# A change to a kernel

A Trainium2 kernel in Tile for eight cores. Each change is traced through the code before it is run; then its result is given, and at the end why.

## The inputs

From the reference program:

~~~python
kernel_name = 'mk_prb_d1_jaxref_r8_db2e30'
~~~

The reference program's inputs, by name, type and shape, before any split over the cores:

~~~text
L0_attn_x: bfloat16 [32, 256, 128]
L0_attn_ln1_g: bfloat16 [128]
L0_attn_ln1_b: bfloat16 [128]
L0_attn_ln2_g: bfloat16 [128]
L0_attn_ln2_b: bfloat16 [128]
L0_attn_rms_in_w: bfloat16 [128]
L0_attn_Wq: bfloat16 [128, 128]
L0_attn_Wk: bfloat16 [128, 128]
L0_attn_Wv: bfloat16 [128, 256]
L0_attn_conv_q_w: bfloat16 [128, 4]
L0_attn_conv_k_w: bfloat16 [128, 4]
L0_attn_conv_v_w: bfloat16 [256, 4]
L0_attn_Wa: bfloat16 [128, 4]
L0_attn_dt_bias: bfloat16 [4]
L0_attn_A_log: bfloat16 [4]
L0_attn_Wb: bfloat16 [128, 4]
L0_attn_Wg: bfloat16 [128, 256]
L0_attn_o_norm_w: bfloat16 [64]
L0_attn_Wo: bfloat16 [256, 128]
L0_attn_W2: bfloat16 [128, 128]
L0_attn_b2: bfloat16 [128]
L0_ffn_shared_up: bfloat16 [2, 64, 128]
L0_ffn_shared_down: bfloat16 [2, 128, 64]
L0_ffn_routed_up: bfloat16 [16, 64, 128]
L0_ffn_routed_down: bfloat16 [16, 128, 64]
L0_ffn_router_w: bfloat16 [16, 128]
~~~

## The kernel

This version passes the check below. Parts that the changes do not touch are left out, as marked.

~~~python
import numpy as np
import ml_dtypes
import concourse.bass as bass
import concourse.tile as tile
from concourse import mybir
from concourse.replica_groups import get_cc_xor_peer_info
BF = mybir.dt.bfloat16
F32 = mybir.dt.float32
I32 = mybir.dt.int32
ALU = mybir.AluOpType
ACT = mybir.ActivationFunctionType
AX = mybir.AxisListType
PSUM = bass.MemoryType.PSUM
DRAM = bass.MemoryType.DRAM
LEVELS = (1, 2, 4, 8, 16, 32)
def input_shard_spec():
    return {"L0_attn_x": (("core_a", "core_b", "hbm"), None, None)}
def _consts():
    p = np.arange(128)
    q = np.arange(128)
    parts = {}
    parts["ident"] = np.eye(128)
    same = (p[:, None] // 64) == (q[None, :] // 64)
    parts["msj"] = same & (p[:, None] > q[None, :])
    parts["mcum"] = same & (p[:, None] <= q[None, :])
    i64 = np.arange(64)
    parts["mle"] = (p[:, None] % 64) <= i64[None, :]
    parts["neg"] = np.where(same & (q[None, :] >= p[:, None]), 0.0, -30000.0)
    parts["i64"] = (p[:, None] % 64) == i64[None, :]
    parts["i32"] = (p[:, None] % 32) == np.arange(32)[None, :]
    parts["chunk"] = (p[:, None] // 64) == np.arange(2)[None, :]
    lv = []
    for m in LEVELS:
        blk = np.arange(32) // m
        i = p % 64
        ok = ((i[:, None] // (2 * m)) == blk[None, :]) & ((i[:, None] % (2 * m)) >= m)
        diag = i[:, None] == (blk * 2 * m + np.arange(32) % m)[None, :]
        lv.append(np.where(ok, -1.0, 0.0) + diag)
    parts["lmask"] = np.concatenate(lv, 1)
    offs, cols, o = {}, [], 0
# ... lines 41 to 45 left out
def kernel(tc, ins, outs):
    import contextlib
    nc = tc.nc
    V, S, G, T, SY = nc.vector, nc.scalar, nc.gpsimd, nc.tensor, nc.sync
    carr, coff = _consts()
    cdram = nc.inline_tensor(carr, name="own_consts")
    low = np.tile((15 - np.arange(16)).astype(np.int32)[None, :], (128, 1))
    ldram = nc.inline_tensor(low, name="own_low")
    edram = nc.inline_tensor(np.tile(np.eye(128), (1, 8)).astype(ml_dtypes.bfloat16), name="own_eye")
    I = {k[3:]: v for k, v in ins.items()}
    NT = 8
    HV = (0, 1)
    es = contextlib.ExitStack()
    with es:
        cp = es.enter_context(tc.tile_pool(name="cp", bufs=1))
        dr = es.enter_context(tc.tile_pool(name="dr", bufs=1, space=DRAM))
        pp = [es.enter_context(tc.tile_pool(name="pp%d" % f, bufs=2, space=PSUM)) for f in HV]
        px = [es.enter_context(tc.tile_pool(name="px%d" % f, bufs=1, space=PSUM)) for f in HV]
        pf = es.enter_context(tc.tile_pool(name="pf", bufs=2, space=PSUM))
        def sb(shape, dt=BF, name=None, tag=None):
            return cp.tile(shape, dt, name=name, tag=tag or name)
        def two(shape, dt=BF, name=None):
            return [sb(shape, dt, name=name + str(f)) for f in HV]
        def dps(f, dt=F32, n=512):
            return pp[f].tile([128, n], dt, name="dps%d" % f, tag="dps%d" % f)
        def xps(f):
            return px[f].tile([128, 512], F32, name="xps%d" % f, tag="xps%d" % f)
        def fps(dt=F32, n=512):
            return pf.tile([128, n], dt, name="fps", tag="fps")
        def rsqrt(v, y, tmp, out=None):
            V.tensor_scalar(y.bitcast(I32), v.bitcast(I32), 1, None, ALU.logical_shift_right)
            V.tensor_scalar(y.bitcast(I32), y.bitcast(I32), -1.0, float(0x5F3759DF), ALU.mult, ALU.add)
            for it in range(2):
                V.tensor_tensor(tmp, y, y, ALU.mult)
                V.scalar_tensor_tensor(tmp, tmp, -0.5, v, ALU.mult, ALU.mult)
                V.scalar_tensor_tensor(y if out is None or it == 0 else out, tmp, 1.5, y, ALU.add, ALU.mult)
# ... lines 82 to 89 left out
        S.dma_start(out=cst[:], in_=cdram[:, :])
        C = {k: cst[:, o:o + n] for k, (o, n) in coff.items()}
        ident = C["ident"]
        def row_bcast(src, n, name, eng, dt=BF):
            t = sb([128, n], dt, name=name)
            eng.dma_start(out=t[:], in_=src[:].unsqueeze(0).to_broadcast([128, n]))
            return t
        g4 = sb([128, 4, 128], name="g4")
        SY.dma_start(out=g4[:], in_=I["attn_ln1_g"][:].unsqueeze(0).unsqueeze(0).to_broadcast([128, 4, 128]))
        b4 = sb([128, 4, 128], name="b4")
        S.dma_start(out=b4[:], in_=I["attn_ln1_b"][:].unsqueeze(0).unsqueeze(0).to_broadcast([128, 4, 128]))
        wqkv = sb([128, 512], name="wqkv")
        cw = sb([128, 512, 4], name="cw")
        rmsw = sb([128, 1], name="rmsw")
        SY.dma_start(out=rmsw[:], in_=I["attn_rms_in_w"][:].unsqueeze(1))
# ... lines 105 to 110 left out
        SY.dma_start(out=wgab[:, 256:260], in_=I["attn_Wa"][:, :])
        SY.dma_start(out=wgab[:, 260:264], in_=I["attn_Wb"][:, :])
        dtb = row_bcast(I["attn_dt_bias"], 4, "dtb", SY)
        alog = row_bcast(I["attn_A_log"], 4, "alog", SY)
        SY.dma_start(out=wgab[:, 0:256], in_=I["attn_Wg"][:, :])
        rw = sb([16, 128], name="rw")
        SY.dma_start(out=rw[:], in_=I["ffn_router_w"][:, :])
        lowc = sb([128, 16], I32, name="lowc")
        SY.dma_start(out=lowc[:], in_=ldram[:, :])
        upn = sb([128, 9, 128], name="upn")
        SY.dma_start(out=upn[:, 0, :], in_=I["ffn_shared_up"][:, :, :].rearrange("s e h -> (s e) h"))
        SY.dma_start(out=upn[:, 1:9, :], in_=I["ffn_routed_up"][:, :, :].rearrange("(a b) e h -> (b e) a h", b=2))
        dnn = sb([128, 18, 64], name="dnn")
        SY.dma_start(out=dnn[:, 0:2, :], in_=I["ffn_shared_down"][:, :, :].rearrange("s h e -> h s e"))
        SY.dma_start(out=dnn[:, 2:18, :], in_=I["ffn_routed_down"][:, :, :].rearrange("s h e -> h s e"))
        TT = [two([128, 2, 4, 128], name="TT%d_" % h) for h in range(4)]
        XB = [[two([128, 4, 128], name="X%d_%d_" % (k, h)) for h in range(4)] for k in range(2)]
        eye4 = edram[:, 0:512].rearrange("p (a i) -> p a i", a=4)
        for k in range(3):
            for f in HV:
                for h in range(4):
                    SY.dma_start(out=TT[h][f][:, 0] if k == 0 else XB[k - 1][h][f][:], in_=eye4)
        X2 = []
        wo = sb([128, 2, 128], name="wo")
        SY.dma_start(out=wo[:], in_=I["attn_Wo"][:, :].rearrange("(a p) d -> p a d", p=128))
        w2 = sb([128, 128], name="w2")
        SY.dma_start(out=w2[:], in_=I["attn_W2"][:, :])
        onw = sb([128, 1], name="onw")
        SY.dma_start(out=onw[0:64, :], in_=I["attn_o_norm_w"][:].unsqueeze(1))
        SY.dma_start(out=onw[64:128, :], in_=I["attn_o_norm_w"][:].unsqueeze(1))
        g2 = sb([128, 1], name="g2")
        SY.dma_start(out=g2[:], in_=I["attn_ln2_g"][:].unsqueeze(1))
        lb2 = sb([128, 1], name="lb2")
        SY.dma_start(out=lb2[:], in_=I["attn_ln2_b"][:].unsqueeze(1))
        b2 = sb([1, 128], name="b2")
        SY.dma_start(out=b2[:], in_=I["attn_b2"][:].unsqueeze(0))
# ... lines 147 to 162 left out
        wtap = sb([128, 4, 512], name="wtap")
# ... lines 164 to 170 left out
        qkv = two([128, 4, 512], name="qkv")
        gs = two([128, 2, 512], name="gs")
        g_all = sb([128, 8, 4], name="g_bf")
        g_bf = [g_all[:, 0:4, :], g_all[:, 4:8, :]]
# ... lines 175 to 177 left out
        last = [None] * 6
        def htile(n, off=3):
            c = (n % 2) * 128 + off
            return hT[n // 4][:, (n % 4) // 2, c:c + 128]
        def norms(f):
# ... lines 183 to 213 left out
            if f == 1:
                S.activation(al[:], alog[:], ACT.Exp)
            return mv, s12
        def xnorm(f, mv, s12):
            for n in range(4):
                G.tensor_scalar(xn[f][:, n, :], x[f][:, n, :], mv[:, n, 0:1], s12[:, 0, n:n + 1], ALU.subtract, ALU.mult)
            ps = fps(BF, 512)
            for n in range(4):
                T.transpose(ps[:, n * 128:(n + 1) * 128], xn[f][:, n, :], ident)
            S.activation(xnT[f][:].rearrange("p n t -> p (n t)"), ps[:], ACT.Copy)
        D = [two([128, 512], name="D%d_" % h) for h in range(4)]
        ab = xps(0)
        zs = {k: sb([128, 8, 8], F32, name="z_" + k) for k in ("z", "a", "w", "y", "e", "d")}
        def gates():
            z, za, w1, y0, ey, dn = (zs[k] for k in ("z", "a", "w", "y", "e", "d"))
            for n in range(8):
                T.matmul(ab[:, n * 8:(n + 1) * 8], htile(n), wgab[:, 256:264], start=True, stop=True)
            V.tensor_tensor(z[:], ab[:, 0:64].rearrange("p (n k) -> p n k", n=8), dtb8[:].unsqueeze(1).to_broadcast([128, 8, 8]), ALU.add)
            V.scalar_tensor_tensor(za[:], z[:], -1.0, z[:], ALU.mult, ALU.max)
            S.activation(za[:], za[:], ACT.Exp, scale=-1.0)
            V.tensor_scalar(w1[:], za[:], 2.0, None, ALU.add)
            V.reciprocal(w1[:], w1[:])
            V.scalar_tensor_tensor(y0[:], za[:], 2.0, w1[:], ALU.mult, ALU.mult)
            e = S.activation(ey[:], y0[:], ACT.Exp)
            V.scalar_tensor_tensor(dn[:], za[:], 1.0, ey[:], ALU.add, ALU.add)
            V.scalar_tensor_tensor(ey[:], za[:], 1.0, ey[:], ALU.add, ALU.subtract)
            V.reciprocal(dn[:], dn[:])
            V.scalar_tensor_tensor(ey[:], ey[:], 2.0, dn[:], ALU.mult, ALU.mult)
            V.scalar_tensor_tensor(ey[:], za[:], 0.02, ey[:], ALU.is_ge, ALU.mult)
            V.tensor_tensor(y0[:], y0[:], ey[:], ALU.add)
            V.scalar_tensor_tensor(z[:], z[:], 0.0, y0[:], ALU.max, ALU.add)
            V.scalar_tensor_tensor(g_all[:], z[:, :, 0:4], -1.0, al[:].unsqueeze(1).to_broadcast([128, 8, 4]), ALU.mult, ALU.mult)
            return e
        def sums(f):
            gflat = g_bf[f].rearrange("p n h -> p (n h)")
            cg = dps(f)
            T.matmul(cg[:, 0:16], C["mcum"], gflat, start=True, stop=True)
            T.matmul(cg[:, 16:32], C["msj"], gflat, start=True, stop=True)
            S.activation(eG[f][:, 0:32], cg[:, 0:32], ACT.Exp)
            rhsD = [sb([128, 4, 64], name="rhsD%d_%d" % (h, f)) for h in range(4)]
            for h in range(4):
                (G if h % 2 else V).tensor_tensor(
                    rhsD[h][:], C["mle"].unsqueeze(1).to_broadcast([128, 4, 64]),
                    g_bf[f][:, :, h:h + 1].to_broadcast([128, 4, 64]), ALU.mult)
            return rhsD
        def decay(f, rhsD):
            for h in range(4):
                ps = dps(f)
                T.matmul(ps[:], C["msj"], rhsD[h][:].unsqueeze(2).to_broadcast([128, 4, 2, 64]), start=True, stop=False)
                T.matmul(ps[:], ident, C["neg"].unsqueeze(1).to_broadcast([128, 4, 128]), start=False, stop=True)
                S.activation(D[h][f][:], ps[:], ACT.Exp)
        ediag = two([128, 8, 32], F32, name="ediag")
        gexp = two([128, 16, 32], name="gexp")
        def chunk_prep(f):
            G.tensor_copy(gexp[f][:], g_bf[f].rearrange("p n h -> p (n h)").unsqueeze(2).to_broadcast([128, 16, 32]))
        def chunk_decay(f):
            cg = dps(f)
            for n in range(4):
                T.matmul(cg[:, 2 * n:2 + 2 * n], gexp[f][:, 4 * n:4 * n + 4, :].rearrange("p h k -> p (h k)"), C["chunk"], start=True, stop=True)
            last[1] = S.activation(eG[f][:, 32:40], cg[:, 0:8], ACT.Exp)
            G.tensor_tensor(ediag[f][:], eG[f][:, 32:40].unsqueeze(2).to_broadcast([128, 8, 32]),
                            C["i32"].unsqueeze(1).to_broadcast([128, 8, 32]), ALU.mult)
        def silu2(dst, ps):
            last[3] = S.activation(dst, ps[:], ACT.Silu)
        def project(f):
            for n in range(4):
                ps = dps(f)
                for i in range(4):
                    T.matmul(ps[:], htile(4 * f + n, i), wtap[:, i, :], start=(i == 0), stop=(i == 3))
                silu2(qkv[f][:, n, :], ps)
        th = [sb([128, 512], F32, name="th%d" % k) for k in range(2)]
        def gate_proj(f):
            for a in range(2):
                ps = fps()
                T.matmul(ps[:], wgab[:, a * 128:(a + 1) * 128], hT[f][:, :, 3:259], start=True, stop=True)
                t = th[a]
                S.activation(t[:], ps[:], ACT.Tanh, scale=0.5)
                V.scalar_tensor_tensor(gs[f][:, a, :], t[:], 1.0, ps[:], ALU.add, ALU.mult)
        kn = two([128, 4, 128], name="kn")
        qn = two([128, 4, 128], name="qn")
        qg = two([128, 4, 128], name="qg")
        kT = two([128, 4, 128], name="kT")
        qT_ = two([128, 4, 128], name="qT_")
        R = two([128, 4, 4, 96], name="R")
        PK = two([128, 4, 4, 192], name="PK")
        Lb = [two([128, 4, 128], name="Lb%d_" % h) for h in range(4)]
        def l2(f):
            qsq = sb([128, 4, 256], name="qsq%d" % f, tag="sq%d" % f)
            V.tensor_tensor(qsq[:], qkv[f][:, :, 0:256], qkv[f][:, :, 0:256], ALU.mult)
            ss = sb([128, 4, 8], F32, name="ss%d" % f)
            V.tensor_reduce(ss[:], qsq[:].rearrange("p n (h d) -> p n h d", d=32), axis=AX.X, op=ALU.add)
            V.tensor_scalar(ss[:], ss[:], 1e-6, None, ALU.add)
            rs = sb([128, 4, 8], F32, name="rs%d" % f)
            tr = sb([128, 4, 8], F32, name="tr%d" % f)
            rsqrt(ss[:], rs[:], tr[:])
            cq = sb([128, 4, 4], F32, name="cq%d" % f)
            V.tensor_scalar(cq[:], rs[:, :, 0:4], 32.0 ** -0.5, None, ALU.mult)
            return cq, rs
        def hv(t, a):
            return t[:, :, a:a + 128].rearrange("p n (h d) -> p n h d", d=32)
        def hb(c, d=32):
            return c.unsqueeze(3).to_broadcast([128, 4, 4, d])
        def scale(f, cq, rs):
            eGi = eG[f][:, 0:16].rearrange("p (n h) -> p n h", n=4)
            eGd = eG[f][:, 16:32].rearrange("p (n h) -> p n h", n=4)
            ck = sb([128, 4, 4], F32, name="ck%d" % f)
            V.tensor_tensor(ck[:], rs[:, :, 4:8], sbeta[f], ALU.mult)
            V.tensor_tensor(hv(kn[f], 0), hv(qkv[f], 128), hb(ck[:]), ALU.mult)
            ps = px[f].tile([128, 512], BF, name="kps%d" % f, tag="xps%d" % f)
            for n in range(4):
                T.transpose(ps[:, n * 128:(n + 1) * 128], kn[f][:, n, :], ident)
            last[0] = S.activation(kT[f][:].rearrange("p n t -> p (n t)"), ps[:], ACT.Copy)
            ckd = sb([128, 4, 4], F32, name="ckd%d" % f)
            V.tensor_tensor(ckd[:], ck[:], eGd, ALU.mult)
            ckd2 = sb([128, 2, 4, 4], F32, name="ckd2%d" % f)
            V.tensor_tensor(ckd2[:].rearrange("p c n h -> p c (n h)"),
                            ckd[:].rearrange("p n h -> p (n h)").unsqueeze(1).to_broadcast([128, 2, 16]),
                            C["chunk"].unsqueeze(2).to_broadcast([128, 2, 16]), ALU.mult)
            ckg = sb([128, 4, 4], F32, name="ckg%d" % f)
            V.scalar_tensor_tensor(ckg[:], ck[:], -1.0, eGi, ALU.mult, ALU.mult)
            cqg = sb([128, 4, 4], F32, name="cqg%d" % f)
            V.tensor_tensor(cqg[:], cq[:], eGi, ALU.mult)
            return cqg, ckd2, ckg
        def pool_copies(f, cq, cqg, ckd2, ckg):
            G.tensor_tensor(hv(qn[f], 0), hv(qkv[f], 0), hb(cq[:]), ALU.mult)
            G.tensor_tensor(R[f][:, :, :, 0:32].rearrange("p h n d -> p n h d"), hv(qkv[f], 128), hb(ckg[:]), ALU.mult)
            G.tensor_tensor(R[f][:, :, :, 32:96].rearrange("p h n d -> p n h d"),
                            qkv[f][:, :, 256:512].rearrange("p n (h d) -> p n h d", d=64), hb(sbeta[f], 64), ALU.mult)
            G.tensor_tensor(hv(qg[f], 0), hv(qkv[f], 0), hb(cqg[:]), ALU.mult)
            for c in range(2):
                G.tensor_tensor(PK[f][:, :, :, 128 + 32 * c:160 + 32 * c].rearrange("p h n d -> p n h d"),
                                hv(qkv[f], 128), hb(ckd2[:, c]), ALU.mult)
        def q_transpose(f):
            ps = dps(f, BF, 512)
            for n in range(4):
                T.transpose(ps[:, n * 128:(n + 1) * 128], qn[f][:, n, :], ident)
            S.activation(qT_[f][:].rearrange("p n t -> p (n t)"), ps[:], ACT.Copy)
        def kq(f, h, which):
            r = slice(32 * h, 32 * h + 32)
            ps = dps(f)
            for n in range(4):
                T.matmul(ps[:, n * 128:(n + 1) * 128], kT[f][r, n, :], (qT_ if which else kT)[f][r, n, :],
                         start=(n == 0), stop=True, skip_group_check=True, tile_position=(32 * h, 0))
            dst = PK[f][:, h, :, 0:128] if which else Lb[h][f][:]
            V.tensor_tensor(dst, ps[:].rearrange("p (n i) -> p n i", n=4),
                            D[h][f][:].rearrange("p (n i) -> p n i", n=4), ALU.mult)
            if not which:
                last[4 + f] = G.affine_select(out=dst, in_=dst, pattern=[[0, 4], [-1, 128]], compare_op=ALU.not_equal, fill=1.0, base=0, channel_multiplier=1)
        gB = sb([128, 8, 1024], name="gB")
        def router():
            ps = fps()
            rps = fps(BF, 1024)
            T.transpose(rps[:, 0:16], rw[:], ident[0:16, 0:16])
            rwT = sb([128, 16], name="rwT")
            V.tensor_copy(rwT[:], rps[:, 0:16])
            for n in range(NT):
                T.matmul(ps[:, n * 16:(n + 1) * 16], xnT[n // 4][:, n % 4, :], rwT[:], start=True, stop=True)
            lg = ps[:, 0:128].rearrange("p (n r) -> p n r", n=NT)
            mx = sb([128, NT], F32, name="mx")
            V.tensor_reduce(mx[:], lg, axis=AX.X, op=ALU.max)
            ee = sb([128, NT, 16], F32, name="ee")
            V.tensor_tensor(ee[:], lg, mx[:].unsqueeze(2).to_broadcast([128, NT, 16]), ALU.subtract)
            last[2] = S.activation(ee[:], ee[:], ACT.Exp)
            es_ = sb([128, NT], F32, name="es")
            V.tensor_reduce(es_[:], ee[:], axis=AX.X, op=ALU.add)
            V.reciprocal(es_[:], es_[:])
            eu = sb([128, NT, 16], F32, name="eu")
            V.tensor_scalar(eu[:].bitcast(I32), ee[:].bitcast(I32), -16, None, ALU.bitwise_and)
            V.tensor_tensor(eu[:].bitcast(I32), eu[:].bitcast(I32), lowc[:].unsqueeze(1).to_broadcast([128, NT, 16]), ALU.bitwise_or)
            m8 = sb([128, NT, 8], F32, name="m8")
            for n in range(NT):
                V.max(m8[:, n, :], eu[:, n, :])
            V.tensor_tensor(eu[:], eu[:], m8[:, :, 3:4].to_broadcast([128, NT, 16]), ALU.is_ge)
            V.tensor_tensor(ee[:], ee[:], eu[:], ALU.mult)
            gt = sb([128, NT, 16], name="gt")
            V.tensor_tensor(gt[:], ee[:], es_[:].unsqueeze(2).to_broadcast([128, NT, 16]), ALU.mult)
            gps = fps(BF, 1024)
            for n in range(NT):
                T.transpose(gps[0:16, n * 128:(n + 1) * 128], gt[:, n, :], ident)
            gT = sb([16, 1024], name="gT")
            V.tensor_copy(gT[:], gps[0:16, :])
            gdr = dr.tile([16, 1024], BF, name="gdr")
            SY.dma_start(out=gdr[:], in_=gT[:])
            gview = gdr[:].rearrange("(a b) t -> b a t", b=2)
            for e in range(2):
                G.dma_start(out=gB[e * 64:(e + 1) * 64, :, :],
                             in_=gview[e].unsqueeze(0).to_broadcast([64, 8, 1024]))
        def cols(t, m, second):
            v = t.rearrange("p n (b s j) -> p (n b) s j", s=2, j=m)
            return v[:, :, 1 if second else 0, :]
        def level(lv, f, h, xp):
            m = LEVELS[lv]
            nb = 32 // m
            lm = C["lmask"][:, lv * 32:(lv + 1) * 32].rearrange("p (b j) -> p b j", j=m)
            end = m == 32
            tt = TT[h][f]
            X = tt[:, 0] if lv == 0 else X2[f][:, 4 * h:4 * h + 4, :] if lv == 3 else XB[lv % 2][h][f][:]
            ps = xp[:, (h % 2) * 256:(h % 2) * 256 + 256]
            for n in range(4):
                src = ident.unsqueeze(1) if lv == 0 else tt[:, 0, n:n + 1, :]
                T.matmul(ps[:, n * 64:(n + 1) * 64], Lb[h][f][:, n, :], cols(src, m, False),
                         start=True, stop=True, skip_group_check=True)
            yield
            xf = cols(X, m, False)
            V.tensor_tensor(xf.rearrange("p (g b) j -> p g b j", b=nb),
                            ps.rearrange("p (g b j) -> p g b j", b=nb, j=m),
                            lm.unsqueeze(1).to_broadcast([128, 8, nb, m]), ALU.mult)
            if lv == 0:
                ps = dps(f, BF, 512)
                for n in range(4):
                    T.transpose(ps[:, n * 128:(n + 1) * 128], X[:, n, :], ident)
                S.activation(tt[:, 1].rearrange("p n i -> p (n i)"), ps[:], ACT.Copy)
                return
            ps = dps(f)
            for n in range(4):
                if not end:
                    T.matmul(ps[:, n * 64:(n + 1) * 64], tt[:, 1, n, :], cols(X[:, n:n + 1, :], m, False),
                             start=True, stop=True, skip_group_check=True)
                T.matmul(ps[:, 256 + n * 64:256 + (n + 1) * 64], X[:, n, :], cols(tt[:, 1, n:n + 1, :], m, True),
                         start=True, stop=True, skip_group_check=True)
            if end:
                S.activation(cols(tt[:, 1], m, True), ps[:, 256:512].rearrange("p (n j) -> p n j", j=m), ACT.Copy)
            else:
                base = tt[:].rearrange("p a n i -> p (a n i)")
                sel = bass.AP(base.tensor, base.offset, [list(base.ap[0]), [512 + m, 2], [2 * m, 8 * nb], [1, m]])
                S.activation(sel, ps[:].rearrange("p (a n j) -> p a n j", a=2, j=m), ACT.Copy)
            if lv in (1, 2):
                SY.dma_start(out=X, in_=eye4)
        def levels():
            for lv in range(6):
                for u in range(2):
                    for f in HV:
                        xp = xps(f)
                        run(level(lv, f, 2 * u, xp), level(lv, f, 2 * u + 1, xp))
                for f in HV:
                    if lv == 1:
                        q_transpose(f)
                    if lv in (2, 3):
                        for h in (2 * lv - 4, 2 * lv - 3):
                            kq(f, h, 1)
        Z = [sb([128, 4, 512], name="Z%d" % f, tag="qkv%d" % f)[:].rearrange("p a b -> p (a b)")[:, 0:1536].rearrange("p (h n d) -> p h n d", h=4, n=4) for f in HV]
        qT = two([128, 4, 128], name="qT")
        AT = two([128, 4, 2, 32], name="AT")
        Sb = two([128, 2, 3, 64], name="Sb")
        og = two([128, 2, 4, 128], name="og")
        osq = [sb([128, 2, 4, 128], name="osq%d" % f, tag="sq%d" % f) for f in HV]
        x1 = two([128, 4, 128], F32, name="x1")
        mines = two([128, 512], name="mines")
        done = []
        def back(f, n0, K):
            nt, tl = slice(n0, n0 + K), "%d_%d" % (f, n0)
            ns = range(n0, n0 + K)
            nb = K // 2
            hs = 4 // K
            for h0 in range(0, 4, hs):
                ps = dps(f)
                for h in range(h0, h0 + hs):
                    for n in ns:
                        o = ((h - h0) * K + n - n0) * 96
                        T.matmul(ps[:, o:o + 96], TT[h][f][:, 1, n, :], R[f][:, h, n, :],
                                 start=(o == 0), stop=True, skip_group_check=True)
                S.activation(Z[f][:, h0:h0 + hs, nt, :].rearrange("p h n d -> p h (n d)"),
                             ps[:, 0:384].rearrange("p (h d) -> p h d", h=hs), ACT.Copy)
            yield
            pB = xps(f)
            first = True
            for c, cn in ((0, ns), (1, ns[::2])):
                for k, n in enumerate(cn):
                    o = c * 64 * K + k * 64
                    for h in range(4):
                        T.matmul(pB[32 * h:32 * h + 32, o:o + 64], PK[f][:, h, n, 128 + 32 * c:160 + 32 * c], Z[f][:, h, n, 32:96],
                                 start=first, stop=True, skip_group_check=True, tile_position=(0, 32 * h))
                    first = False
            for m0 in range(n0, n0 + K, 2):
                ps = dps(f)
                for k in range(2):
                    n = m0 + k
                    T.matmul(ps[:, k * 192:k * 192 + 128], qg[f][:, n, :], ident, start=(k == 0), stop=False, skip_group_check=True)
                    for h in range(4):
                        T.matmul(ps[32 * h:32 * h + 32, k * 192:(k + 1) * 192], Z[f][:, h, n, 0:32], PK[f][:, h, n, :],
                                 start=False, stop=True, skip_group_check=True, tile_position=(0, 32 * h))
                pv = ps[:, 0:384].rearrange("p (n d) -> p n d", d=192)
                V.tensor_tensor(AT[f][:, m0:m0 + 2].rearrange("p n c d -> p n (c d)"), pv[:, :, 128:192],
                                ediag[f][:, 2 * m0:2 * m0 + 4, :].rearrange("p (n c) d -> p n (c d)", c=2), ALU.add)
                S.activation(qT[f][:, m0:m0 + 2, :], pv[:, :, 0:128], ACT.Copy)
            yield
            b0 = n0 // 2
            bs = slice(b0, b0 + nb)
            B0 = pB[:, 0:64 * K].rearrange("p (b s v) -> p b s v", s=2, v=64)
            B1 = pB[:, 64 * K:64 * K + 64 * nb].rearrange("p (b v) -> p b v", v=64)
            V.tensor_copy(Sb[f][:, bs, 0, :], B0[:, :, 0, :])
            for j, dst in ((1, B1), (2, B0[:, :, 1, :])):
                for b in range(nb):
                    for h in range(4):
                        r = slice(32 * h, 32 * h + 32)
                        n = n0 + 2 * b
                        a = AT[f][r, n, 1, :] if j == 1 else AT[f][r, n + 1, 0, :]
                        T.matmul(dst[r, b, :], a, Sb[f][r, b0 + b, j - 1, :], start=False, stop=True,
                                 skip_group_check=True, tile_position=(32 * h, 32 * h))
                V.tensor_copy(Sb[f][:, bs, j, :], dst)
                yield
            for hh in range(2):
                ps = dps(f)
                for k in range(2):
                    h = 2 * hh + k
                    for n in ns:
                        o = (n - n0) * 128
                        T.matmul(ps[64 * k:64 * k + 64, o:o + 128], Z[f][:, h, n, 32:96], PK[f][:, h, n, 0:128],
                                 start=(n == n0), stop=False, skip_group_check=True, tile_position=(0, 64 * k))
                for j in (1, 2, 3):
                    for b in range(nb):
                        for k in range(2):
                            h = 2 * hh + k
                            r = slice(32 * h, 32 * h + 32)
                            n, c = n0 + 2 * b + j // 2, j % 2
                            o = (n - n0) * 128 + c * 64
                            T.matmul(ps[64 * k:64 * k + 64, o:o + 64], Sb[f][r, b0 + b, j - 1, :],
                                     qT[f][r, n, c * 64:c * 64 + 64], start=False, stop=True, skip_group_check=True,
# ... lines 532 to 561 left out
            W = 128 * K
# ... lines 563 to 624 left out
        def ffn_up(f):
            with tc.issue_after(last[1].ins):
                for a in range(9):
                    ps = fps()
                    T.matmul(ps[:], upT[:, a, :], xnT[f][:].rearrange("p n t -> p (n t)"), start=True, stop=True)
                    S.activation(act[f][:, a, :], ps[:], ACT.Gelu)
                    if a > 0:
                        (V if f and a % 2 else G).tensor_tensor(act[f][:, a, :], act[f][:, a, :], gB[:, a - 1, f * 512:(f + 1) * 512], ALU.mult)
        def ffn_down(f):
            ps = fps()
            T.matmul(ps[:], ident, x[f][:].rearrange("p n d -> p (n d)"), start=True, stop=False, skip_group_check=True)
            for n in range(4):
                for a in range(9):
                    T.matmul(ps[:, n * 128:(n + 1) * 128], act[f][:, a, n * 128:(n + 1) * 128], dnT[:, a, :],
                             start=False, stop=(a == 8), skip_group_check=True)
            S.activation(xs[f][:], ps[:], ACT.Copy)
        def run(*gens):
            gens = list(gens)
            while gens:
                for g in list(gens):
                    try:
                        next(g)
                    except StopIteration:
                        gens.remove(g)
        nm = [norms(f) for f in HV]
        ey_exp = gates()
        for f in HV:
            xnorm(f, *nm[f])
        router()
        with tc.issue_after(ey_exp.ins), tc.issue_after(last[2].ins):
            for f in HV:
                project(f)
        for f in HV:
            X2.append(sb([128, 16, 128], name="X2%d" % f, tag=("cw", "wtap")[f]))
            for k in range(2):
                SY.dma_start(out=X2[f][:, 8 * k:8 * k + 8, :], in_=edram[:, :].rearrange("p (a i) -> p a i", a=8))
        recv = dr.tile([8, 8, 128, 128], BF, name="recv")
        for f in HV:
            chunk_prep(f)
        with tc.issue_after(last[3].ins):
            S.activation(sb_all[:], zs["z"][:, :, 4:8], ACT.Exp, scale=-0.5)
            nr, sc = [], []
            for f in HV:
                nr.append(l2(f))
            for f in HV:
                rd = sums(f)
                sc.append(scale(f, *nr[f]))
                decay(f, rd)
                for h in range(4):
                    kq(f, h, 0)
                chunk_decay(f)
            for f in HV:
                with tc.issue_after(last[5].ins):
                    pool_copies(f, nr[f][0], *sc[f])
        with tc.issue_after(last[0].ins):
            ffn_weights()
            for f in HV:
                gate_proj(f)
        levels()
# ... lines 684 to 695 left out
        parts = [(f, n0) for f in HV for n0 in (0, 2)]
        with tc.collective(replica_groups=[list(range(8))], shared_outs=[recv[:]], sems=4) as cc:
            for k, (f, n0) in enumerate(parts):
                for arm in tc.SwitchCoreId([mybir.EngineType.Pool]):
                    rank = arm.logical % 8
                    def route(r):
                        return get_cc_xor_peer_info(arm.logical - rank + r, r, node_id_4=arm.node_id_4)
# ... lines 703 to 707 left out
                    else:
                        if k == 0:
                            cc.wait_entry_barrier(synchronizes=[recv[:]])
                        got = sum(bin(route(r).peer_dma_mask).count("1") for r in range(1, 8))
                        cc.wait_inc(cc.sems[k], 2 * got, acquire=[recv[:, 4 * f + n0:4 * f + n0 + 2]])
        orow = outs[0][:, :, :].flatten_outer_dims().rearrange("(r n p) d -> r n (p d)", r=8, p=128)
        with tc.If(pid == 0):
# ... lines 715 to 720 left out
~~~

## The check

Each version is built for the chip and then run in the instruction-level simulator with its race detector on. The run must end, and the outputs must be finite and agree with the reference within bounds. A version can fail by a data race, a semaphore race, a deadlock, NaN or inf, wrong values, a read of memory that it has not written, or a refusal by the build. The simulator fills memory that was never written with NaN and refuses most reads of bytes that still belong to an earlier tile. Tile gives a tile its slot at its first write; tiles of one tag take their slots in the order in which the code first writes them, while other ready work may be reordered; a deadlock over slots is found when the kernel is built. The race detector takes semaphore waits and drains, with what follows from them, as order. Queue order serves between TensorE's matmuls and transposes, except in the row-tile case below; on another engine it does not order a compute instruction's write after an earlier compute instruction's read, whatever the distance. It also counts as data races, when nothing orders them, two engines on one PSUM bank and 32-partition quadrant, reads included; two matmuls from different row tiles of one tiling mode into one bank and quadrant; and two Pool instructions in which different Q7 cores both read or both write the same 16 partitions, the cores being counted from each operand's start partition. A wait on an engine's compute instruction covers its earlier compute instructions. Most reads of SBUF or PSUM bytes last written under another tensor's name are refused, padding included.

## Change 1, to the kernel above

~~~diff
--- before.py
+++ after.py
@@ -25,7 +25,9 @@
     parts["mcum"] = same & (p[:, None] <= q[None, :])
     i64 = np.arange(64)
     parts["mle"] = (p[:, None] % 64) <= i64[None, :]
-    parts["neg"] = np.where(same & (q[None, :] >= p[:, None]), 0.0, -30000.0)
+    parts["neg"] = np.where(i64[None, :] >= p[:, None] % 64, 0.0, -30000.0)
+    step = (i64[None, :] % 2 == 1) & (p[:, None] % 64 + 1 == i64[None, :])
+    parts["pair"] = np.where(step, -1.0, 0.0) + ((p[:, None] % 64) == i64[None, :])
     parts["i64"] = (p[:, None] % 64) == i64[None, :]
     parts["i32"] = (p[:, None] % 32) == np.arange(32)[None, :]
     parts["chunk"] = (p[:, None] // 64) == np.arange(2)[None, :]
@@ -51,7 +53,7 @@
     cdram = nc.inline_tensor(carr, name="own_consts")
     low = np.tile((15 - np.arange(16)).astype(np.int32)[None, :], (128, 1))
     ldram = nc.inline_tensor(low, name="own_low")
-    edram = nc.inline_tensor(np.tile(np.eye(128), (1, 8)).astype(ml_dtypes.bfloat16), name="own_eye")
+    edram = nc.inline_tensor(np.tile(np.eye(64), (2, 8)).astype(ml_dtypes.bfloat16), name="own_eye")
     I = {k[3:]: v for k, v in ins.items()}
     NT = 8
     HV = (0, 1)
@@ -123,14 +125,13 @@
         dnn = sb([128, 18, 64], name="dnn")
         SY.dma_start(out=dnn[:, 0:2, :], in_=I["ffn_shared_down"][:, :, :].rearrange("s h e -> h s e"))
         SY.dma_start(out=dnn[:, 2:18, :], in_=I["ffn_routed_down"][:, :, :].rearrange("s h e -> h s e"))
-        TT = [two([128, 2, 4, 128], name="TT%d_" % h) for h in range(4)]
-        XB = [[two([128, 4, 128], name="X%d_%d_" % (k, h)) for h in range(4)] for k in range(2)]
-        eye4 = edram[:, 0:512].rearrange("p (a i) -> p a i", a=4)
-        for k in range(3):
-            for f in HV:
-                for h in range(4):
-                    SY.dma_start(out=TT[h][f][:, 0] if k == 0 else XB[k - 1][h][f][:], in_=eye4)
-        X2 = []
+        TU = [two([128, 2, 2, 4, 64], name="TU%d_" % u) for u in range(2)]
+        XL = [[two([128, 2, 4, 64], name="X%d_%d_" % (lv, u)) for u in range(2)] for lv in range(5)]
+        eye8 = edram[:, :].rearrange("p (h n i) -> p h n i", h=2, n=4)
+        for lv in range(-1, 5):
+            for u in range(2):
+                for f in HV:
+                    SY.dma_start(out=TU[u][f][:, 0] if lv < 0 else XL[lv][u][f][:], in_=eye8)
         wo = sb([128, 2, 128], name="wo")
         SY.dma_start(out=wo[:], in_=I["attn_Wo"][:, :].rearrange("(a p) d -> p a d", p=128))
         w2 = sb([128, 128], name="w2")
@@ -221,7 +222,7 @@
             for n in range(4):
                 T.transpose(ps[:, n * 128:(n + 1) * 128], xn[f][:, n, :], ident)
             S.activation(xnT[f][:].rearrange("p n t -> p (n t)"), ps[:], ACT.Copy)
-        D = [two([128, 512], name="D%d_" % h) for h in range(4)]
+        D = [two([128, 512], name="D%d_" % u) for u in range(2)]
         ab = xps(0)
         zs = {k: sb([128, 8, 8], F32, name="z_" + k) for k in ("z", "a", "w", "y", "e", "d")}
         def gates():
@@ -250,18 +251,20 @@
             T.matmul(cg[:, 0:16], C["mcum"], gflat, start=True, stop=True)
             T.matmul(cg[:, 16:32], C["msj"], gflat, start=True, stop=True)
             S.activation(eG[f][:, 0:32], cg[:, 0:32], ACT.Exp)
-            rhsD = [sb([128, 4, 64], name="rhsD%d_%d" % (h, f)) for h in range(4)]
-            for h in range(4):
-                (G if h % 2 else V).tensor_tensor(
-                    rhsD[h][:], C["mle"].unsqueeze(1).to_broadcast([128, 4, 64]),
-                    g_bf[f][:, :, h:h + 1].to_broadcast([128, 4, 64]), ALU.mult)
+            rhsD = [sb([128, 2, 4, 64], name="rhsD%d_%d" % (u, f)) for u in range(2)]
+            for u in range(2):
+                for k in range(2):
+                    h = 2 * u + k
+                    (G if k else V).tensor_tensor(
+                        rhsD[u][:, k], C["mle"].unsqueeze(1).to_broadcast([128, 4, 64]),
+                        g_bf[f][:, :, h:h + 1].to_broadcast([128, 4, 64]), ALU.mult)
             return rhsD
         def decay(f, rhsD):
-            for h in range(4):
+            for u in range(2):
                 ps = dps(f)
-                T.matmul(ps[:], C["msj"], rhsD[h][:].unsqueeze(2).to_broadcast([128, 4, 2, 64]), start=True, stop=False)
-                T.matmul(ps[:], ident, C["neg"].unsqueeze(1).to_broadcast([128, 4, 128]), start=False, stop=True)
-                S.activation(D[h][f][:], ps[:], ACT.Exp)
+                T.matmul(ps[:], C["msj"], rhsD[u][:].rearrange("p h n i -> p (h n i)"), start=True, stop=False)
+                T.matmul(ps[:], ident, C["neg"].unsqueeze(1).to_broadcast([128, 8, 64]), start=False, stop=True)
+                S.activation(D[u][f][:], ps[:], ACT.Exp)
         ediag = two([128, 8, 32], F32, name="ediag")
         gexp = two([128, 16, 32], name="gexp")
         def chunk_prep(f):
@@ -295,8 +298,8 @@
         kT = two([128, 4, 128], name="kT")
         qT_ = two([128, 4, 128], name="qT_")
         R = two([128, 4, 4, 96], name="R")
-        PK = two([128, 4, 4, 192], name="PK")
-        Lb = [two([128, 4, 128], name="Lb%d_" % h) for h in range(4)]
+        PK = two([128, 4, 4, 96], name="PK")
+        Lb = [two([128, 2, 4, 64], name="Lb%d_" % u) for u in range(2)]
         def l2(f):
             qsq = sb([128, 4, 256], name="qsq%d" % f, tag="sq%d" % f)
             V.tensor_tensor(qsq[:], qkv[f][:, :, 0:256], qkv[f][:, :, 0:256], ALU.mult)
@@ -325,40 +328,41 @@
             last[0] = S.activation(kT[f][:].rearrange("p n t -> p (n t)"), ps[:], ACT.Copy)
             ckd = sb([128, 4, 4], F32, name="ckd%d" % f)
             V.tensor_tensor(ckd[:], ck[:], eGd, ALU.mult)
-            ckd2 = sb([128, 2, 4, 4], F32, name="ckd2%d" % f)
-            V.tensor_tensor(ckd2[:].rearrange("p c n h -> p c (n h)"),
-                            ckd[:].rearrange("p n h -> p (n h)").unsqueeze(1).to_broadcast([128, 2, 16]),
-                            C["chunk"].unsqueeze(2).to_broadcast([128, 2, 16]), ALU.mult)
             ckg = sb([128, 4, 4], F32, name="ckg%d" % f)
             V.scalar_tensor_tensor(ckg[:], ck[:], -1.0, eGi, ALU.mult, ALU.mult)
             cqg = sb([128, 4, 4], F32, name="cqg%d" % f)
             V.tensor_tensor(cqg[:], cq[:], eGi, ALU.mult)
-            return cqg, ckd2, ckg
-        def pool_copies(f, cq, cqg, ckd2, ckg):
+            return cqg, ckd, ckg
+        def pool_copies(f, cq, cqg, ckd, ckg):
             G.tensor_tensor(hv(qn[f], 0), hv(qkv[f], 0), hb(cq[:]), ALU.mult)
             G.tensor_tensor(R[f][:, :, :, 0:32].rearrange("p h n d -> p n h d"), hv(qkv[f], 128), hb(ckg[:]), ALU.mult)
             G.tensor_tensor(R[f][:, :, :, 32:96].rearrange("p h n d -> p n h d"),
                             qkv[f][:, :, 256:512].rearrange("p n (h d) -> p n h d", d=64), hb(sbeta[f], 64), ALU.mult)
             G.tensor_tensor(hv(qg[f], 0), hv(qkv[f], 0), hb(cqg[:]), ALU.mult)
-            for c in range(2):
-                G.tensor_tensor(PK[f][:, :, :, 128 + 32 * c:160 + 32 * c].rearrange("p h n d -> p n h d"),
-                                hv(qkv[f], 128), hb(ckd2[:, c]), ALU.mult)
+            G.tensor_tensor(PK[f][:, :, :, 64:96].rearrange("p h n d -> p n h d"), hv(qkv[f], 128), hb(ckd[:]), ALU.mult)
         def q_transpose(f):
             ps = dps(f, BF, 512)
             for n in range(4):
                 T.transpose(ps[:, n * 128:(n + 1) * 128], qn[f][:, n, :], ident)
             S.activation(qT_[f][:].rearrange("p n t -> p (n t)"), ps[:], ACT.Copy)
-        def kq(f, h, which):
-            r = slice(32 * h, 32 * h + 32)
+        def kq(f, u, which):
             ps = dps(f)
-            for n in range(4):
-                T.matmul(ps[:, n * 128:(n + 1) * 128], kT[f][r, n, :], (qT_ if which else kT)[f][r, n, :],
-                         start=(n == 0), stop=True, skip_group_check=True, tile_position=(32 * h, 0))
-            dst = PK[f][:, h, :, 0:128] if which else Lb[h][f][:]
-            V.tensor_tensor(dst, ps[:].rearrange("p (n i) -> p n i", n=4),
-                            D[h][f][:].rearrange("p (n i) -> p n i", n=4), ALU.mult)
+            for k in range(2):
+                r = slice(64 * u + 32 * k, 64 * u + 32 * k + 32)
+                for n in range(4):
+                    o = (k * 4 + n) * 64
+                    for c in range(2):
+                        cc = slice(64 * c, 64 * c + 64)
+                        T.matmul(ps[cc, o:o + 64], kT[f][r, n, cc], (qT_ if which else kT)[f][r, n, cc],
+                                 start=True, stop=True, skip_group_check=True, tile_position=(64 * u + 32 * k, 64 * c))
+            dst = PK[f][:, 2 * u:2 * u + 2, :, 0:64] if which else Lb[u][f][:]
+            V.tensor_tensor(dst, ps[:].rearrange("p (h n i) -> p h n i", h=2, n=4),
+                            D[u][f][:].rearrange("p (h n i) -> p h n i", h=2, n=4), ALU.mult)
             if not which:
-                last[4 + f] = G.affine_select(out=dst, in_=dst, pattern=[[0, 4], [-1, 128]], compare_op=ALU.not_equal, fill=1.0, base=0, channel_multiplier=1)
+                for c in range(2):
+                    d = Lb[u][f][64 * c:64 * c + 64].rearrange("p h n i -> p (h n) i")
+                    last[4 + f] = G.affine_select(out=d, in_=d, pattern=[[0, 8], [-1, 64]], compare_op=ALU.not_equal,
+                                                  fill=1.0, base=0, channel_multiplier=1)
         gB = sb([128, 8, 1024], name="gB")
         def router():
             ps = fps()
@@ -399,58 +403,57 @@
                 G.dma_start(out=gB[e * 64:(e + 1) * 64, :, :],
                              in_=gview[e].unsqueeze(0).to_broadcast([64, 8, 1024]))
         def cols(t, m, second):
-            v = t.rearrange("p n (b s j) -> p (n b) s j", s=2, j=m)
+            v = t.rearrange("p h n (b s j) -> p (h n b) s j", s=2, j=m)
             return v[:, :, 1 if second else 0, :]
-        def level(lv, f, h, xp):
+        def ncols(t, m, second):
+            return t.rearrange("p (b s j) -> p b s j", s=2, j=m)[:, :, 1 if second else 0, :]
+        CH = (slice(0, 64), slice(64, 128))
+        def tri(ps, o, w, lhs, rhs):
+            for k in range(2):
+                for n in range(4):
+                    q = o + (k * 4 + n) * w
+                    for c in range(2):
+                        T.matmul(ps[CH[c], q:q + w], lhs(CH[c], k, n), rhs(CH[c], k, n), start=True, stop=True,
+                                 skip_group_check=True, tile_position=(64 * c, 64 * c))
+        def level(lv, f, u, xp):
             m = LEVELS[lv]
             nb = 32 // m
-            lm = C["lmask"][:, lv * 32:(lv + 1) * 32].rearrange("p (b j) -> p b j", j=m)
+            lm = C["lmask"][:, lv * 32:(lv + 1) * 32]
             end = m == 32
-            tt = TT[h][f]
-            X = tt[:, 0] if lv == 0 else X2[f][:, 4 * h:4 * h + 4, :] if lv == 3 else XB[lv % 2][h][f][:]
-            ps = xp[:, (h % 2) * 256:(h % 2) * 256 + 256]
-            for n in range(4):
-                src = ident.unsqueeze(1) if lv == 0 else tt[:, 0, n:n + 1, :]
-                T.matmul(ps[:, n * 64:(n + 1) * 64], Lb[h][f][:, n, :], cols(src, m, False),
-                         start=True, stop=True, skip_group_check=True)
-            yield
+            tt, L = TU[u][f], Lb[u][f]
+            X = tt[:, 0] if lv == 0 else XL[lv - 1][u][f][:]
+            ps = xp[:, u * 256:u * 256 + 256]
+            tri(ps, 0, 32, lambda c, k, n: L[c, k, n, :],
+                lambda c, k, n: ncols(C["i64"][c] if lv == 0 else tt[c, 0, k, n, :], m, False))
             xf = cols(X, m, False)
             V.tensor_tensor(xf.rearrange("p (g b) j -> p g b j", b=nb),
                             ps.rearrange("p (g b j) -> p g b j", b=nb, j=m),
-                            lm.unsqueeze(1).to_broadcast([128, 8, nb, m]), ALU.mult)
+                            lm.rearrange("p (b j) -> p b j", j=m).unsqueeze(1).to_broadcast([128, 8, nb, m]), ALU.mult)
             if lv == 0:
-                ps = dps(f, BF, 512)
-                for n in range(4):
-                    T.transpose(ps[:, n * 128:(n + 1) * 128], X[:, n, :], ident)
-                S.activation(tt[:, 1].rearrange("p n i -> p (n i)"), ps[:], ACT.Copy)
+                V.tensor_tensor(tt[:, 1].rearrange("p h n i -> p (h n) i"), L[:].rearrange("p h n i -> p (h n) i"),
+                                C["pair"].unsqueeze(1).to_broadcast([128, 8, 64]), ALU.mult)
                 return
             ps = dps(f)
-            for n in range(4):
-                if not end:
-                    T.matmul(ps[:, n * 64:(n + 1) * 64], tt[:, 1, n, :], cols(X[:, n:n + 1, :], m, False),
-                             start=True, stop=True, skip_group_check=True)
-                T.matmul(ps[:, 256 + n * 64:256 + (n + 1) * 64], X[:, n, :], cols(tt[:, 1, n:n + 1, :], m, True),
-                         start=True, stop=True, skip_group_check=True)
+            if not end:
+                tri(ps, 0, 32, lambda c, k, n: tt[c, 1, k, n, :], lambda c, k, n: ncols(X[c, k, n, :], m, False))
+            tri(ps, 256, 32, lambda c, k, n: X[c, k, n, :], lambda c, k, n: ncols(tt[c, 1, k, n, :], m, True))
             if end:
                 S.activation(cols(tt[:, 1], m, True), ps[:, 256:512].rearrange("p (n j) -> p n j", j=m), ACT.Copy)
             else:
-                base = tt[:].rearrange("p a n i -> p (a n i)")
+                base = tt[:].rearrange("p a h n i -> p (a h n i)")
                 sel = bass.AP(base.tensor, base.offset, [list(base.ap[0]), [512 + m, 2], [2 * m, 8 * nb], [1, m]])
                 S.activation(sel, ps[:].rearrange("p (a n j) -> p a n j", a=2, j=m), ACT.Copy)
-            if lv in (1, 2):
-                SY.dma_start(out=X, in_=eye4)
         def levels():
+            xp = [xps(f) for f in HV]
             for lv in range(6):
                 for u in range(2):
                     for f in HV:
-                        xp = xps(f)
-                        run(level(lv, f, 2 * u, xp), level(lv, f, 2 * u + 1, xp))
+                        level(lv, f, u, xp[f])
                 for f in HV:
                     if lv == 1:
                         q_transpose(f)
                     if lv in (2, 3):
-                        for h in (2 * lv - 4, 2 * lv - 3):
-                            kq(f, h, 1)
+                        kq(f, lv - 2, 1)
         Z = [sb([128, 4, 512], name="Z%d" % f, tag="qkv%d" % f)[:].rearrange("p a b -> p (a b)")[:, 0:1536].rearrange("p (h n d) -> p h n d", h=4, n=4) for f in HV]
         qT = two([128, 4, 128], name="qT")
         AT = two([128, 4, 2, 32], name="AT")
@@ -470,8 +473,9 @@
                 for h in range(h0, h0 + hs):
                     for n in ns:
                         o = ((h - h0) * K + n - n0) * 96
-                        T.matmul(ps[:, o:o + 96], TT[h][f][:, 1, n, :], R[f][:, h, n, :],
-                                 start=(o == 0), stop=True, skip_group_check=True)
+                        for c in range(2):
+                            T.matmul(ps[CH[c], o:o + 96], TU[h // 2][f][CH[c], 1, h % 2, n, :], R[f][CH[c], h, n, :],
+                                     start=True, stop=True, skip_group_check=True, tile_position=(64 * c, 64 * c))
                 S.activation(Z[f][:, h0:h0 + hs, nt, :].rearrange("p h n d -> p h (n d)"),
                              ps[:, 0:384].rearrange("p (h d) -> p h d", h=hs), ACT.Copy)
             yield
@@ -481,21 +485,26 @@
                 for k, n in enumerate(cn):
                     o = c * 64 * K + k * 64
                     for h in range(4):
-                        T.matmul(pB[32 * h:32 * h + 32, o:o + 64], PK[f][:, h, n, 128 + 32 * c:160 + 32 * c], Z[f][:, h, n, 32:96],
-                                 start=first, stop=True, skip_group_check=True, tile_position=(0, 32 * h))
+                        T.matmul(pB[32 * h:32 * h + 32, o:o + 64], PK[f][CH[c], h, n, 64:96], Z[f][CH[c], h, n, 32:96],
+                                 start=first, stop=True, skip_group_check=True, tile_position=(64 * c, 32 * h))
                     first = False
             for m0 in range(n0, n0 + K, 2):
                 ps = dps(f)
                 for k in range(2):
                     n = m0 + k
-                    T.matmul(ps[:, k * 192:k * 192 + 128], qg[f][:, n, :], ident, start=(k == 0), stop=False, skip_group_check=True)
+                    T.matmul(ps[:, k * 192:(k + 1) * 192].rearrange("p (c d) -> p c d", c=2)[:, :, 0:64], qg[f][:, n, :],
+                             ident.rearrange("p (c i) -> p c i", c=2), start=(k == 0), stop=False, skip_group_check=True)
+                for k in range(2):
+                    n = m0 + k
                     for h in range(4):
-                        T.matmul(ps[32 * h:32 * h + 32, k * 192:(k + 1) * 192], Z[f][:, h, n, 0:32], PK[f][:, h, n, :],
-                                 start=False, stop=True, skip_group_check=True, tile_position=(0, 32 * h))
-                pv = ps[:, 0:384].rearrange("p (n d) -> p n d", d=192)
-                V.tensor_tensor(AT[f][:, m0:m0 + 2].rearrange("p n c d -> p n (c d)"), pv[:, :, 128:192],
-                                ediag[f][:, 2 * m0:2 * m0 + 4, :].rearrange("p (n c) d -> p n (c d)", c=2), ALU.add)
-                S.activation(qT[f][:, m0:m0 + 2, :], pv[:, :, 0:128], ACT.Copy)
+                        for c in range(2):
+                            o = k * 192 + c * 96
+                            T.matmul(ps[32 * h:32 * h + 32, o:o + 96], Z[f][CH[c], h, n, 0:32], PK[f][CH[c], h, n, :],
+                                     start=False, stop=True, skip_group_check=True, tile_position=(64 * c, 32 * h))
+                pv = ps[:, 0:384].rearrange("p (n d) -> p n d", d=96)
+                V.tensor_tensor(AT[f][:, m0:m0 + 2].rearrange("p n c d -> p (n c) d"), pv[:, :, 64:96],
+                                ediag[f][:, 2 * m0:2 * m0 + 4, :], ALU.add)
+                S.activation(qT[f][:, m0:m0 + 2, :].rearrange("p n (c i) -> p (n c) i", c=2), pv[:, :, 0:64], ACT.Copy)
             yield
             b0 = n0 // 2
             bs = slice(b0, b0 + nb)
@@ -518,8 +527,10 @@
                     h = 2 * hh + k
                     for n in ns:
                         o = (n - n0) * 128
-                        T.matmul(ps[64 * k:64 * k + 64, o:o + 128], Z[f][:, h, n, 32:96], PK[f][:, h, n, 0:128],
-                                 start=(n == n0), stop=False, skip_group_check=True, tile_position=(0, 64 * k))
+                        for c in range(2):
+                            T.matmul(ps[64 * k:64 * k + 64, o + 64 * c:o + 64 * c + 64], Z[f][CH[c], h, n, 32:96],
+                                     PK[f][CH[c], h, n, 0:64], start=(n == n0 and c == 0), stop=False,
+                                     skip_group_check=True, tile_position=(64 * c, 64 * k))
                 for j in (1, 2, 3):
                     for b in range(nb):
                         for k in range(2):
@@ -654,10 +665,6 @@
         with tc.issue_after(ey_exp.ins), tc.issue_after(last[2].ins):
             for f in HV:
                 project(f)
-        for f in HV:
-            X2.append(sb([128, 16, 128], name="X2%d" % f, tag=("cw", "wtap")[f]))
-            for k in range(2):
-                SY.dma_start(out=X2[f][:, 8 * k:8 * k + 8, :], in_=edram[:, :].rearrange("p (a i) -> p a i", a=8))
         recv = dr.tile([8, 8, 128, 128], BF, name="recv")
         for f in HV:
             chunk_prep(f)
@@ -670,8 +677,8 @@
                 rd = sums(f)
                 sc.append(scale(f, *nr[f]))
                 decay(f, rd)
-                for h in range(4):
-                    kq(f, h, 0)
+                for u in range(2):
+                    kq(f, u, 0)
                 chunk_decay(f)
             for f in HV:
                 with tc.issue_after(last[5].ins):
~~~

### Trace

1. Hunks in order.
   - Constants: `neg` becomes 64 columns wide, `pair` is new, and `own_eye` becomes a tiled 64-wide identity.
   - Tiles: `TT`, `XB` and `X2` give way to `TU` (4 tiles of 2 KiB per partition) and `XL` (20 tiles of 1 KiB).
   - `D`, `rhsD` and `Lb` are packed two heads per tile, keeping only the diagonal 64x64 blocks. `PK` goes from 192 to 96 columns, and `ckd2` is removed.
   - `kq` takes a head pair `u` and writes both heads into one `dps` bank, with row tiles 64u+32k and column tiles 64c.
   - `level` and `tri` use tiles (64c, 64c). `levels` holds one `xps(f)` throughout.
   - `back`: four matmul groups are split by chunk into row tiles 64c.
   - The main body drops the `X2` loads and calls `kq(f, u, 0)`.

2. Constants. `C["neg"].unsqueeze(1).to_broadcast([128, 8, 64])` gives 512 columns, equal to one `ps` bank. With `msj` confined to a chunk and rows p, the in-chunk mask `i64 >= p % 64` is what the former mask held on its diagonal blocks. The tail of `_consts` is left out; the printed `C = {k: cst[:, o:o + n] ...}` takes offsets by name, so a new part finds its own columns.

3. Identity and first writers. `eye8` views [128, 512] as (2, 4, 64), and each 64-row half holds eye(64). The loop `lv in range(-1, 5)` fills `TU[u][f][:, 0]` and all 20 `XL` tiles. `level` at lv 1..5 reads `XL[lv - 1]`, so indices 0..4 are all written. `TU[:, 1]` is first written whole at lv 0 by the `pair` product. Is every byte of it defined? 8 x 64 columns are written, so yes.

4. Space. `TT` 16 KiB plus `XB` 16 KiB become `TU` 8 KiB plus `XL` 20 KiB. `D`, `Lb` and `PK` shrink. The sum falls.

5. Level 0 arithmetic. X = diag + (-1)·(Lᵀ) at odd row i, even column i-1. Its transpose has -L[p, p+1] for even p and L's unit diagonal. `pair` has -1 where q is odd and p+1 = q, and 1 on the diagonal, so L times `pair` equals Xᵀ. The removed PE transpose is replaced correctly.

6. Later levels. For m = 2, nb = 16: `sel` steps a by 512+2, with 8·16 blocks at step 4 and 2 elements, so 256 elements per a. `ps` holds a = 0 at columns 0..255 and a = 1 at 256..511, in order (k·4+n)·32. These agree. At m = 32 only columns 256..511 are written and only those are read.

7. Do the `tri` tiles clash in a bank? c = 0 reads rows 0-63 and writes partitions 0-63; c = 1 reads rows 64-127 and writes partitions 64-127. The row tiles differ but so do the quadrants. The shared `xp[f]` bank also has VectorE reading one u half while PE writes the other; Tile serializes two engines on one bank. The tile position `(64 * c, 64 * c)` keeps this group clean.

8. `affine_select` on partitions 64..127 uses `d = Lb[u][f][64 * c:64 * c + 64]`, in place, after a VectorE write. The two Pool instructions of a pair touch disjoint partitions of `Lb`. If the channel index counts from the operand's start, the diagonal is hit in both chunks. The Trainium skill does not say how it counts; that stays a small doubt about values.

9. `kq`, by hand with f = 0, u = 0, which = 0. `ps = dps(f)` is one bank of 512 fp32.
   - k = 0: r = 0..31, tile row 0; n = 0, c = 0 writes partitions 0-63, columns 0-63; c = 1 writes partitions 64-127; up to n = 3, columns 192-255.
   - k = 1: r = 32..63, tile row 32; n = 0, c = 0 writes partitions 0-63, columns 256-319, and so on to 511.

   Do the row tiles 0 and 32 share a bank and quadrants? Yes: same `ps`, quadrants 0-1 for c = 0 and 2-3 for c = 1. Both use K = 32 and M = 64, so one tiling mode. Before the change each `kq` call had one row tile, `tile_position=(32 * h, 0)`, and its own `dps` tile.

10. Does something order k = 0 before k = 1? Both are TensorE, with no intervening reader: VectorE reads `ps` only after all 16 matmuls. There is no dependency through another engine, since the operands `kT` are ready for both. Under Tile two TensorE instructions get queue order only. The Trainium skill's PSUM page states that different row tiles may not access one bank at the same time and that two such writes in one bank and quadrant raise the collision; the check counts queue order between TensorE instructions except across row tiles. Disjoint columns do not help, because the rule goes by bank and quadrant. The finding is a data race in the first `kq(f, 0, 0)`.

11. `back`, `TU` times `R`: position (64c, 64c), disjoint quadrants, clean.

12. `back`, `pB`: c = 0 uses row tile 0, column 32h; c = 1 uses row tile 64, column 32h. For h = 0 both write partitions 0-31 of the one `pB` bank: K = 64, M = 32 in both, no wait between. This is the same fault. Formerly the operands spanned all 128 rows, position (0, 32h).

13. `back`, `Z` with `PK`: for k = 0, h = 0, c = 0 writes columns 0-95 and c = 1 writes 96-191 of partitions 0-31 from row tiles 0 and 64: again the fault. The accumulation itself holds: the `qg` matmul with start at k = 0 clears the bank, k = 1 overwrites, and `Z` adds on 64 columns and overwrites 32.

14. `back`, output group: position (64c, 64k), c = 0 and c = 1 into partitions 64k.. of the same `ps`: the same fault. The `Sb` products at (32h, 32h) are unchanged and stay one quadrant per row tile.

15. Weighing. Space, first writes and level arithmetic close. The race in `kq` is met first, follows from fixed tile positions, and holds on any schedule, since nothing separates k = 0 from k = 1; three further places in `back` repeat it. The `affine_select` doubt ranks well below. The forecast is that the race detector will report a PSUM race between matmuls of different row tiles.

Verdict before the run: it fails with a data race (chance of passing: 4 in 100).

### Result

The version failed with a data race.

~~~text
concourse.bass_interp.WorkerRaceCondition: Worker process crashed during simulation: 1 (exit code 1), 2 (exit code 1), 3 (exit code 1), 4 (exit code 1), 5 (exit code 1), 6 (exit code 1), 7 (exit code 1), 8 (exit code 1)
Worker 1 raised bass_rust.PsumBankConflict: PSUM bank conflict (core 0): PE WRITE(dps0_686) and the earlier PE WRITE(dps0_686) both use PSUM bank 0, partitions 0-31, and nothing orders them: the earlier instruction is PE instruction #294 and engine PE is only synchronized with PE instructions through #280. PSUM collision: two Tensor Engine matmuls from different row tiles (stationary operands at SBUF partitions 0 and 32, tiling mode 32x64) write the same PSUM bank quadrant (partitions 0-63 and 0-63) without ordering. The PE array runs different row tiles of one tiling mode concurrently; on trn [cut]
Prior Instruction I-693 :  PE Matmult out=[dt.float32@dps0_686_set+192:[[512, 64], [1, 64]]] in=[dt.bfloat16@kT0_316_set+384:[[512, 32], [1, 64]], dt.bfloat16@kT0_316_set+384:[[512, 32], [1, 64]]] start_tensor_calc=True stop_tensor_calc=True tile_size=(32, 64) tile_position=(0, 0) ldweights=False  layer=timed_kernel
Current Instruction I-695 :  PE Matmult out=[dt.float32@dps0_686_set+256:[[512, 64], [1, 64]]] in=[dt.bfloat16@kT0_316_set+16384:[[512, 32], [1, 64]], dt.bfloat16@kT0_316_set+16384:[[512, 32], [1, 64]]] start_tensor_calc=True stop_tensor_calc=True tile_size=(32, 64) tile_position=(32, 0) ldweights=False  layer=timed_kernel
Prior Instruction Traceback:
File "kernel.py", line 681, in kernel
kq(f, u, 0)
File "kernel.py", line 356, in kq
T.matmul(ps[cc, o:o + 64], kT[f][r, n, cc], (qT_ if which else kT)[f][r, n, cc],
~~~

## Trying a fix

Steps 9 and 10 found this: I-693 at position (0, 0) and I-695 at (32, 0) write `dps0_686`, partitions 0-63. Steps 12 to 14 name the repeats in `back`. `kq` needs one bank per row tile; `back` needs full-row operands, zero outside the chunk.

~~~diff
--- before.py
+++ after.py
@@ -347,21 +347,21 @@
             S.activation(qT_[f][:].rearrange("p n t -> p (n t)"), ps[:], ACT.Copy)
         def kq(f, u, which):
-            ps = dps(f)
             for k in range(2):
+                ps = dps(f)
                 r = slice(64 * u + 32 * k, 64 * u + 32 * k + 32)
                 for n in range(4):
-                    o = (k * 4 + n) * 64
+                    o = n * 64
                     for c in range(2):
                         cc = slice(64 * c, 64 * c + 64)
                         T.matmul(ps[cc, o:o + 64], kT[f][r, n, cc], (qT_ if which else kT)[f][r, n, cc],
                                  start=True, stop=True, skip_group_check=True, tile_position=(64 * u + 32 * k, 64 * c))
-            dst = PK[f][:, 2 * u:2 * u + 2, :, 0:64] if which else Lb[u][f][:]
-            V.tensor_tensor(dst, ps[:].rearrange("p (h n i) -> p h n i", h=2, n=4),
-                            D[u][f][:].rearrange("p (h n i) -> p h n i", h=2, n=4), ALU.mult)
+                dst = PK[f][:, 2 * u + k, :, 0:64] if which else Lb[u][f][:, k]
+                V.tensor_tensor(dst, ps[:, 0:256].rearrange("p (n i) -> p n i", n=4),
+                                D[u][f][:, k * 256:(k + 1) * 256].rearrange("p (n i) -> p n i", n=4), ALU.mult)
             if not which:
                 for c in range(2):
-                    d = Lb[u][f][64 * c:64 * c + 64].rearrange("p h n i -> p (h n) i")
+                    d = Lb[u][f][:].rearrange("p h n i -> p (h n) i")
                     last[4 + f] = G.affine_select(out=d, in_=d, pattern=[[0, 8], [-1, 64]], compare_op=ALU.not_equal,
-                                                  fill=1.0, base=0, channel_multiplier=1)
+                                                  fill=1.0, base=-64 * c, channel_multiplier=1)
         gB = sb([128, 8, 1024], name="gB")
         def router():
@@ -455,5 +455,8 @@
                     if lv in (2, 3):
                         kq(f, lv - 2, 1)
-        Z = [sb([128, 4, 512], name="Z%d" % f, tag="qkv%d" % f)[:].rearrange("p a b -> p (a b)")[:, 0:1536].rearrange("p (h n d) -> p h n d", h=4, n=4) for f in HV]
+        zt = two([128, 3072], name="Z")
+        for f in HV:
+            G.memset(zt[f][:], 0.0)
+        Z = [zt[f][:].rearrange("p (c h n d) -> p c h n d", c=2, h=4, n=4) for f in HV]
         qT = two([128, 4, 128], name="qT")
         AT = two([128, 4, 2, 32], name="AT")
@@ -477,6 +480,7 @@
                             T.matmul(ps[CH[c], o:o + 96], TU[h // 2][f][CH[c], 1, h % 2, n, :], R[f][CH[c], h, n, :],
                                      start=True, stop=True, skip_group_check=True, tile_position=(64 * c, 64 * c))
-                S.activation(Z[f][:, h0:h0 + hs, nt, :].rearrange("p h n d -> p h (n d)"),
-                             ps[:, 0:384].rearrange("p (h d) -> p h d", h=hs), ACT.Copy)
+                for c in range(2):
+                    S.activation(Z[f][CH[c], c, h0:h0 + hs, nt, :].rearrange("p h n d -> p h (n d)"),
+                                 ps[CH[c], 0:384].rearrange("p (h d) -> p h d", h=hs), ACT.Copy)
             yield
             pB = xps(f)
@@ -486,6 +490,6 @@
                     o = c * 64 * K + k * 64
                     for h in range(4):
-                        T.matmul(pB[32 * h:32 * h + 32, o:o + 64], PK[f][CH[c], h, n, 64:96], Z[f][CH[c], h, n, 32:96],
-                                 start=first, stop=True, skip_group_check=True, tile_position=(64 * c, 32 * h))
+                        T.matmul(pB[32 * h:32 * h + 32, o:o + 64], PK[f][:, h, n, 64:96], Z[f][:, c, h, n, 32:96],
+                                 start=first, stop=True, skip_group_check=True, tile_position=(0, 32 * h))
                     first = False
             for m0 in range(n0, n0 + K, 2):
@@ -500,6 +504,6 @@
                         for c in range(2):
                             o = k * 192 + c * 96
-                            T.matmul(ps[32 * h:32 * h + 32, o:o + 96], Z[f][CH[c], h, n, 0:32], PK[f][CH[c], h, n, :],
-                                     start=False, stop=True, skip_group_check=True, tile_position=(64 * c, 32 * h))
+                            T.matmul(ps[32 * h:32 * h + 32, o:o + 96], Z[f][:, c, h, n, 0:32], PK[f][:, h, n, :],
+                                     start=False, stop=True, skip_group_check=True, tile_position=(0, 32 * h))
                 pv = ps[:, 0:384].rearrange("p (n d) -> p n d", d=96)
                 V.tensor_tensor(AT[f][:, m0:m0 + 2].rearrange("p n c d -> p (n c) d"), pv[:, :, 64:96],
@@ -529,7 +533,7 @@
                         o = (n - n0) * 128
                         for c in range(2):
-                            T.matmul(ps[64 * k:64 * k + 64, o + 64 * c:o + 64 * c + 64], Z[f][CH[c], h, n, 32:96],
-                                     PK[f][CH[c], h, n, 0:64], start=(n == n0 and c == 0), stop=False,
-                                     skip_group_check=True, tile_position=(64 * c, 64 * k))
+                            T.matmul(ps[64 * k:64 * k + 64, o + 64 * c:o + 64 * c + 64], Z[f][:, c, h, n, 32:96],
+                                     PK[f][:, h, n, 0:64], start=(n == n0 and c == 0), stop=False,
+                                     skip_group_check=True, tile_position=(0, 64 * k))
                 for j in (1, 2, 3):
                     for b in range(nb):
~~~

Each `kq` bank now has one row tile, and `Z` carries zeros outside its chunk, so three groups in `back` start at row 0. `Z` adds 12 KiB per partition, under the 18 KiB that the change freed. Full-partition `affine_select` with `base=-64 * c` removes a possible hidden clash of Q7 cores on partitions 64-127. Unseen lines that use `Z`, and the form of `G.memset`, are the remaining risks; both look small. Chance of passing: 80 in 100.

The patched version passed the check.

The pass confirms that the four printed places no longer trip the detector; a chip was not used. The patch cures the fault: `kq` gives each row tile its own `dps` tile, and `back` uses 128 rows. It gives up the row split of three matmul groups and `Z`'s shared slot. "`back` needs full-row operands" is too strong: separate banks also satisfy the rule. "`kq` needs one bank per row tile" is too strong as well: an ordering between the row tiles other than TensorE queue order would also do. The "hidden clash" was not shown by a message. The check's rule does support the concern: the Q7 cores are counted from the operand's start partition, so an `affine_select` that starts at partition 64 gives partitions 64-127 to cores 0 to 3, while a full-partition Pool instruction such as the one that writes `ediag` gives them to cores 4 to 7. Without a wait between two such instructions this is a race.

## Why change 1 failed

The deciding rule, in the Trainium skill's PSUM page and in the message: row tiles of one tiling mode run concurrently and must not write one bank and quadrant without ordering. Before the change each `kq` call had one row tile and its own `dps` tile, and the three groups in `back` used 128-row operands at row tile 0. A chip is harmed: the page measured `PSUM_COLLISION`, status 1004, at four or more columns; here there are 64.

The trace in hindsight. Steps 9 and 10 decided it, and they hold. Steps 12 to 14 named three more such pairs in `back`; the run stopped before them, and the patched version has none, since all three return to row tile 0. The doubt in step 8 is not settled but removed: the patched `affine_select` covers all 128 partitions with `base=-64 * c`, so it no longer matters whether the channel index counts from the operand's start. Step 8 compared only the two Pool instructions of a pair, not full-partition Pool instructions near them. The (64c, 64c) tiles of steps 7 and 11 stay in the patched version and pass with disjoint quadrants. Step 2 rested partly on the left-out tail of `_consts`.

To carry over. When matmuls are packed or split so that their stationary operands start at different partitions, check for each PSUM bank and quadrant that only one row tile of a tiling mode writes it, unless something other than TensorE queue order separates the writes.
